# A change to a kernel

A Trainium2 kernel in raw Bass. Each change is traced through the code before it is run; then its result is given, and at the end why.

## The inputs

From the reference program:

~~~python
kernel_name = 'mk_prb_d2_jaxref_r8_25bf72'
~~~

The reference program's inputs, by name, type and shape:

~~~text
L0_attn_x: float32 [4, 256, 512]
L0_attn_Win: float32 [64, 512]
L0_attn_bin: float32 [64]
L0_attn_ln1_w: float32 [4, 64]
L0_attn_ln1_b: float32 [4, 64]
L0_attn_phz_re: float32 [4, 64]
L0_attn_phz_im: float32 [4, 64]
L0_attn_lc_re: float32 [4, 64]
L0_attn_lc_im: float32 [4, 64]
L0_attn_sc_lin: float32 [4, 64]
L0_attn_ln2_w: float32 [4, 64]
L0_attn_ln2_b: float32 [4, 64]
L0_attn_W1: float32 [4, 256, 64]
L0_attn_b1: float32 [4, 256]
L0_attn_W2: float32 [4, 64, 256]
L0_attn_b2: float32 [4, 64]
L0_attn_lnl_w: float32 [64]
L0_attn_lnl_b: float32 [64]
L0_attn_Wout: float32 [512, 64]
L0_attn_bout: float32 [512]
L0_ffn_gate_t: int32 [1792, 512]
L0_ffn_up_t: int32 [1792, 512]
L0_ffn_down_t: int32 [512, 1792]
L0_ffn_gate_s: float32 [1792]
L0_ffn_up_s: float32 [1792]
L0_ffn_down_s: float32 [512]
L1_attn_mask: int32 [512, 512]
L1_attn_weight: float32 [512, 512]
L1_attn_bias: float32 [512]
L1_ffn_U1: float32 [512, 128]
L1_ffn_V1: float32 [128, 2752]
L1_ffn_U2: float32 [1376, 128]
L1_ffn_V2: float32 [128, 512]
L1_ffn_b1: float32 [2752]
L1_ffn_b2: float32 [512]
~~~

## The kernel

This version passes the check below. Parts that the changes do not touch are left out, as marked.

~~~python
from contextlib import ExitStack
import concourse.bass as bass
from concourse import mybir
F32 = mybir.dt.float32
F32R = mybir.dt.float32r
F16 = mybir.dt.float16
I32 = mybir.dt.int32
ALU = mybir.AluOpType
ACT = mybir.ActivationFunctionType
AX = mybir.AxisListType
P = 128
NTOK, D = 1024, 512
NBLK = 2
BT = NTOK // NBLK
TPB = BT // P
KT = D // P
SEQ = 256
SPB = BT // SEQ
DEPTH, DIM, DFF = 4, 64, 256
FH = DFF // P
FF = 1792
FT = FF // P
INTER, RANK = 1376, 128
IT = -(-INTER // P)
MB = 32
EPS = 1e-5
NSTAGE = 6
UNITS = 3
RING = 6
DPIECES = 4
EARLY = (("ident", P), ("sign", 1), ("gate_s", FT), ("up_s", FT), ("re", DEPTH), ("im", DEPTH),
# ... lines 32 to 34 left out
LATE = (("win", KT * DIM), ("w2", DEPTH * FH * DIM), ("twoeye", DIM), ("blockones", P))
def columns(parts):
    at, n = {}, 0
    for name, width in parts:
        at[name] = n
        n += width
    return at, n
EARLY_AT, N_EARLY = columns(EARLY)
LATE_AT, N_LATE = columns(LATE)
def chunks_of(total):
    return [(c, min(c + D, total)) for c in range(0, total, D)]
V1_CHUNKS = chunks_of(2 * INTER)
U2_CHUNKS = chunks_of(IT * RANK)
def build_order():
    def ln_big(layer, b):
        return ([("stats", layer, b, t) for t in range(TPB)] + [("root", layer, b, 0, TPB)]
                + [("norm", layer, b, t) for t in range(TPB)])
    def chain(b):
        jobs = [(0, [("win", b), ("ln", b)]), (LN_SLOTS, [("scale", b)])]
        for l in range(DEPTH):
            jobs += [(1, [("t1", b, l)]), (1, [("scan", b, l)]), (SCAN_SLOTS, [("z", b, l), ("ln", b)]),
                     (LN_SLOTS, [("scale", b)]), (1, [("t3", b, l)]), (1, [("low", b)]),
                     (LOW_SLOTS, [("w1", b, l)]), (ACT_SLOTS, [("w2", b, l), ("ln", b)]),
                     (LN_SLOTS, [("scale", b)])]
        jobs += [(1, [("tf", b)]), (1, [("low", b)]), (LOW_SLOTS, [("wo", b, 0), ("wo", b, 1)]),
                 (1, [("wo", b, 2), ("wo", b, 3)])]
        return jobs
# ... lines 62 to 68 left out
    after = [[] for _ in slots]
# ... lines 70 to 75 left out
        after[up_at(0, f)].append(("cast", "down", f))
    for at, step in zip(LN_AT, ln_big(0, 1)):
        after[at].append(step)
    for i in range(GROWTHS):
        for part in range(4):
            after[GROW_AT[i] + (part if i == GROWTHS - 1 else 0)].append(("grow", i, part))
    after[GROW_AT[-1] + 3].append(("lower",))
    for t in range(TPB):
        after[XT_AT + XT_STEP * t].append(("xt", 1, t))
    for b in range(NBLK):
        after[XBIAS_AT[b]].append(("xbias", b))
    for i in range(DEPTH * DFF // D):
        after[W1_AT + i].append(("cast", "W1", i))
# ... lines 89 to 105 left out
        after[last[1] - WMASK_BEFORE + k].append(("wmask", k))
        after[min(last[1] + 1 + k, n_slots - 1)].append(("cast", "w", k))
    placed = [step for slot in after for step in slot]
    assert placed.index(("lower",)) < placed.index(("scan", 0, 0))
    order = [("seed",)]
    for t in range(TPB + 3):
        if t < TPB:
            order += [("stats", 0, 0, t), ("root", 0, 0, t, 1)]
        if 1 <= t <= TPB:
            order.append(("norm", 0, 0, t - 1))
        if 2 <= t <= TPB + 1:
            order.append(("xt", 0, t - 2))
        if 2 <= t <= 3:
            order.append(("cast", ("gate", "up")[t - 2], 0))
        if 3 <= t:
            order.append(("first", t - 3))
    order += [("cast", k, 1) for k in ("gate", "up")] + [("rows",)]
    ln1 = ln_big(1, 0)
    ln1_at = last[0] + LN1_AFTER
    stats_done = 0
# ... lines 126 to 161 left out
CHAIN_START = (3, 12)
LN_SLOTS, SCAN_SLOTS = 2, 3.3
LOW_SLOTS, ACT_SLOTS = 2, 2.6
LN_AT = (1, 2, 3, 3, 3, 5, 5, 6, 8)
XT_AT, XT_STEP = 5, 2
GROWTHS = SEQ.bit_length() - 1
POOL_GROWTHS = 6
GROW_AT = (0, 0, 0, 0, 0, 0, 3, 4)
W1_AT, WOUT_AT = 6, 31
XBIAS_AT = (12, 16)
ACT_UPS = 6
LN1_AFTER = 2
WMASK_BEFORE = 4
U1_BEFORE_END = 4
FILL_AT = 1
LAG = 3
YBIAS_AT = ((4, 5, 6, 7), (1, 3, 5, 7))
def cast_by_act(kind, i):
    return kind == "down" or i == 0 or (kind == "up" and 1 < i < ACT_UPS)
def place_psum(order):
    where, turns, n = {}, [0] * (RING + 2), 0
    open_bank = None
    def take(key, bank=None):
        nonlocal n
        if bank is None:
            n += n % RING == open_bank
            bank = n % RING
            n += 1
        turns[bank] += 1
        where[key] = (bank, turns[bank])
    for f in ("gate", "up"):
        take((f, 0, 0))
    for step in order:
        kind = step[0]
        if step[1:] == (0, 0) and kind in ("gate", "up"):
            continue
        if kind in ("xt", "yt", "t1", "t3", "tf", "wo", "maskones", "gate", "up", "u1"):
# ... lines 199 to 215 left out
def two_layers(nc: bass.Bass, x, gate, up, down, mask, weight, v1, u2, u1, v2, params, params2, wide64,
               rows, rows64, out):
    order = build_order()
    psum_at = place_psum(order)
    casts = [s[1:] for s in order if s[0] == "cast"]
# ... lines 221 to 223 left out
    source = {"gate": gate, "up": up, "down": down, "mask": mask, "w": weight}
    with ExitStack() as ctx:
        def sb(name, shape, dt=F32, at=ctx):
            return at.enter_context(nc.sbuf_tensor(name, shape, dt))
        def sem(name):
            return ctx.enter_context(nc.semaphore(name))
        def overlay(first, second):
            size = lambda group: sum(w * (2 if dt == F16 else 4) for _, w, dt in group)
            small, large = sorted((first, second), key=size)
            with ExitStack() as s:
                tiles = {n: s.enter_context(nc.sbuf_tensor(n, [P, w], dt)) for n, w, dt in small}
            tiles |= {n: ctx.enter_context(nc.sbuf_tensor(n, [P, w], dt)) for n, w, dt in large}
            return tiles
        X = sb("X", [P, NTOK // P, D])
        XN = sb("XN", [P, TPB, D])
        stage = sb("stage", [P, NSTAGE, D], I32)
        early, late = sb("early", [P, N_EARLY]), sb("late", [P, N_LATE])
# ... lines 241 to 259 left out
        mini = []
        for b in range(NBLK):
            mini += [(f"lno{b}", TPB * P, F32), (f"ymini{b}", BT, F32),
                     (f"yff{b}", FH * BT, F32)]
        r4 = overlay(mini + [("rot", DEPTH * 2 * (SEQ + 1), F32)],
                     [("Wh", KT * D, F32R), ("Wl", KT * D, F32R)])
        U1h, U1l = sb("U1h", [P, KT * RANK], F32R), sb("U1l", [P, KT * RANK], F32R)
        silu = sb("silu", [P, UNITS, BT])
# ... lines 268 to 273 left out
        root = [sb(f"root{i}", [P, TPB]) for i in range(NBLK + 1)]
        cen = sb("cen", [P, TPB, DIM])
        powers = sb("powers", [P, 2, TPB])
        pz = sb("pz", [P, 8, DEPTH])
        scan0 = sb("scan0", [P, DEPTH])
        rad = sb("rad", [P, DEPTH])
        msum = sb("msum", [P, KT * D // MB])
        m01 = sb("m01", [P, KT * D // MB])
        tile = lambda group, name, a: group[name][:].rearrange("p (a n) -> p a n", a=a)
        XT = tile(r0, "XT", KT)
        xh = [tile(r0, "xh0", KT), tile(r5, "xh1", KT)]
        xl = [tile(r0, "xl0", KT), tile(r5, "xl1", KT)]
        yh = [tile(r0, "yh0", KT), tile(r2, "yh1", KT)]
        yl = [tile(r0, "yl0", KT), tile(r2, "yl1", KT)]
        codes = {"gate": tile(r1, "gatew", FT), "up": tile(r1, "upw", FT), "down": tile(r3, "downw", FT)}
# ... lines 289 to 292 left out
        uscan = [r6[f"uscan{b}"][:] for b in range(NBLK)]
        xs = [r6[f"xs{b}"][:] for b in range(NBLK)]
        yff = [tile(r4, f"yff{b}", FH) for b in range(NBLK)]
        rot_t = r4["yff0"][:].rearrange("p (l c t) -> p l c t", l=DEPTH, c=2)
        rot = r4["rot"][:].rearrange("p (l c t) -> p l c t", l=DEPTH, c=2)
        Wh, Wl = tile(r4, "Wh", KT), tile(r4, "Wl", KT)
        split = {"U1": (U1h[:], U1l[:]), "V1": (r1["V1h"][:], r1["V1l"][:]),
                 "U2": (r5["U2h"][:], U2l[:]), "V2": (r3["V2h"][:], r3["V2l"][:]),
                 "w": (r4["Wh"][:], r4["Wl"][:]), "W1": (W1h[:], W1l[:]), "Wout": (Wouth[:], Woutl[:])}
        ph, pl = xs
        zh, zl = (r3[n][:] for n in ("zh", "zl"))
        def col(name, i=0, n=1):
            tile, at = (early, EARLY_AT[name]) if name in EARLY_AT else (late, LATE_AT[name])
            return tile[:, at + i:at + i + n]
# ... lines 307 to 309 left out
        DOWN_S, BOUT = range(2)
        bias = tile(r3, "bias", 2)
        banks = [ctx.enter_context(nc.psum_tensor(f"bank{i}", [P, D], F32)) for i in range(RING + 2)]
        h = [banks[RING + b][:, 0:TPB * DIM].rearrange("p (t d) -> p t d", t=TPB) for b in range(NBLK)]
        x_in = [sem(f"x_in{t}") for t in range(NTOK // P)]
        prm_in, late_in, bc_in, row64_in = sem("prm_in"), sem("late_in"), sem("bc_in"), sem("row64_in")
        bias_in = sem("bias_in")
        stage_in = [sem(f"stage_in{i}") for i in range(NSTAGE)]
        full = [sem(f"psum_full{i}") for i in range(RING + 2)]
        dve_chain, pool_chain = sem("dve_chain"), sem("pool_chain")
        xn_ready = sem("xn_ready")
        xt_hi, xt_lo = sem("xt_hi"), sem("xt_lo")
# ... lines 322 to 330 left out
        hid_hi, hid_lo = sem("hid_hi"), sem("hid_lo")
        h_full = [sem(f"h_full{b}") for b in range(NBLK)]
        ln_ready = [sem(f"ln_ready{b}") for b in range(NBLK)]
        y_ready = [sem(f"y_ready{b}") for b in range(NBLK)]
        z_ready = [sem(f"z_ready{b}") for b in range(NBLK)]
        ff_ready = [sem(f"ff_ready{b}") for b in range(NBLK)]
        size_ready, rad_ready = sem("size_ready"), sem("rad_ready")
        tables_ready = sem("tables_ready")
        p_hi, p_lo, z_hi, z_lo = sem("p_hi"), sem("p_lo"), sem("z_hi"), sem("z_lo")
        out_ready, out_done = sem("out_ready"), sem("out_done")
        down_read = sem("down_read")
# ... lines 342 to 346 left out
        root_ready = [sem(f"root_ready{i}") for i in range(NBLK + 1)]
        def wait_full(eng, key):
            bank, turn = psum_at[key]
            eng.wait_ge(full[bank], turn)
        def released(key):
            kind, b, *rest = key if len(key) > 1 else (*key, 0)
            at = b * TPB + (rest[0] if rest else 0) + 1
            return {
                "xt": lambda: (xt_hi, at),
                "yt": lambda: (yt_lo, at),
                "t1": lambda: (y_ready[b], 2 * rest[0] + 1),
                "t3": lambda: (y_ready[b], 2 * rest[0] + 2),
# ... lines 359 to 372 left out
        def wait_bank(pe, key):
            bank, turn = psum_at[key]
            if turn > 1:
                pe.wait_ge(*released(tenant[bank, turn - 1]))
        def bank_of(key):
            return banks[psum_at[key][0]]
        def full_of(key):
            return full[psum_at[key][0]]
        def landed(eng, cast):
            n = casts.index(cast)
            eng.wait_ge(stage_in[n % NSTAGE], 16 * (n // NSTAGE + 1))
        def wait_codes(eng, *cast):
            by = "act" if cast in ternary["act"] else "dve"
            eng.wait_ge(codes_ready[by], ternary[by].index(cast) + 1)
        def slot(cast):
            return casts.index(cast) % NSTAGE
        def chunk_range(kind, i):
            c0, c1 = {"V1": V1_CHUNKS, "U2": U2_CHUNKS}[kind][i] if kind in ("V1", "U2") else \
                (i * D, (i + 1) * D)
            return c0, c1
        def unit(b, f):
            return b * FT + f
        def unit1(b, i):
            return NBLK * FT + b * IT + i
        rows_of = lambda i: min(P, INTER - i * P)
        ln_count = 2 * DEPTH + 1
        def growth(eng, i, part):
            n = 1 << i
            known, grown, other = rot[:, :, :, 1:n + 1], rot[:, :, :, n + 1:2 * n + 1], rot_t[:, :, :, 0:n]
            if part < 2:
                nth = rot[:, :, part:part + 1, n:n + 1].to_broadcast([P, DEPTH, 2, n])
                return eng.tensor_tensor(other if part else grown, known, nth, ALU.mult)
            c = part - 2
            return eng.tensor_tensor(grown[:, :, c, :], grown[:, :, c, :], other[:, :, 1 - c, :],
                                     ALU.add if c else ALU.subtract)
        block = ctx.enter_context(nc.Block())
        @block.sync
        def _(sp):
            sp.dma_start(X[:, 0, :], x[0]).then_inc(x_in[0], 16)
            sp.dma_start(early[:], params).then_inc(prm_in, 16)
            def load(n):
                kind, i = casts[n]
                if n >= NSTAGE:
                    before = casts[n - NSTAGE]
                    if before[0] in codes:
                        wait_codes(sp, *before)
                    elif before in general:
                        sp.wait_ge(part_lo, general.index(before) + 1)
                    else:
                        sp.wait_ge(masked, before[1] + 1)
                if kind in ("V1", "U2", "W1", "Wout"):
                    c0, c1 = chunk_range(kind, i)
                    at = DEPTH * DFF if kind == "Wout" else 0
                    src = {"V1": v1, "U2": u2}.get(kind, wide64)[:, at + c0:at + c1]
                elif kind in ("U1", "V2"):
                    src, c0, c1 = (u1 if kind == "U1" else v2), 0, D
                else:
                    src, c0, c1 = source[kind][i], 0, D
                dst = stage[:, n % NSTAGE, 0:c1 - c0]
                if kind not in ("gate", "up", "down", "mask"):
                    dst = dst.bitcast(F32)
                sp.dma_start(dst, src).then_inc(stage_in[n % NSTAGE], 16)
            for t in range(1, TPB):
                sp.dma_start(X[:, t, :], x[t]).then_inc(x_in[t], 16)
            for n in range(4):
                load(n)
            sp.dma_start(tmp[:, 0:(DEPTH + 1) * DIM], rows64[0].partition_broadcast(P)).then_inc(row64_in, 16)
            sp.dma_start(late[:], params2).then_inc(late_in, 16)
            for t in range(TPB, 2 * TPB):
                sp.dma_start(X[:, t, :], x[t]).then_inc(x_in[t], 16)
            for n in range(4, 12):
                load(n)
            sp.dma_start(bc[:], rows[0:2].partition_broadcast(P)).then_inc(bc_in, 16)
            for n in range(12, len(casts)):
                load(n)
            wait_full(sp, ("down", 1, TPB - 1))
            sp.dma_start(bias, rows[2:4].partition_broadcast(P)).then_inc(bias_in, 16)
            for t in range(NTOK // P):
                sp.wait_ge(out_ready, t + 1)
                sp.dma_start(out[t], X[:, t, :]).then_inc(out_done, 16)
            sp.wait_ge(out_done, 16 * (NTOK // P))
        @block.tensor
        def _(pe):
            def transpose_tile(key, ready, count):
                wait_bank(pe, key)
                pe.wait_ge(ready, count)
                for k in range(KT):
                    mm = pe.transpose(bank_of(key)[:, k * P:(k + 1) * P],
                                      XN[:, key[2], k * P:(k + 1) * P], ident)
                mm.then_inc(full_of(key), 1)
            def three_passes(dst, lhs, rhs, first, last):
                pe.matmul(dst, lhs[0], rhs[0], start=first, stop=False)
                pe.matmul(dst, lhs[0], rhs[1], start=False, stop=False)
                return pe.matmul(dst, lhs[1], rhs[0], start=False, stop=last)
            def low_rank_down(b, i):
                n = unit1(b, i)
                pe.wait_ge(hid_lo, n + 1)
                if i == 0:
                    if b == 0:
                        pe.wait_ge(part_lo, general.index(("U2", 0)) + 1)
                        pe.wait_ge(ln_ready[0], ln_count)
                    else:
                        pe.wait_ge(z_lo, 1)
                if b == 0 and i * RANK // D > 0:
                    pe.wait_ge(part_lo, general.index(("U2", i * RANK // D)) + 1)
                K, c = rows_of(i), slice(i * RANK, (i + 1) * RANK)
                mm = three_passes(banks[RING][:], [w[0:K, c] for w in split["U2"]],
                                  [a[0:K, n % UNITS, :] for a in (acth, actl)], i == 0, i == IT - 1)
                return mm.then_inc(full[RING] if i == IT - 1 else act_used, 1)
            def add_row(b, i, first):
                pe.matmul(banks[RING + b][:, 0:TPB * DIM], onesr[:],
                          rowhl[:, i:i + 1, :].to_broadcast([P, TPB, DIM]),
                          start=first, stop=False, skip_group_check=True)
            def gate_up(key, c, f):
                kind, b = key[0:2]
                for k in range(KT):
                    w = codes[kind][:, f, k * P:(k + 1) * P]
                    pe.matmul(bank_of(key)[:, c], w, xh[b][:, k, c], start=(k == 0), stop=False)
                    mm = pe.matmul(bank_of(key)[:, c], w, xl[b][:, k, c], start=False, stop=(k == KT - 1))
                return mm
            pe.wait_ge(prm_in, 16)
            for step in order:
                kind = step[0]
                if kind in ("xt", "yt"):
                    layer = 0 if kind == "xt" else 1
                    transpose_tile(step, xn_ready, (layer * NBLK + step[1]) * TPB + step[2] + 1)
                elif kind == "win":
                    b = step[1]
                    pe.wait_ge(xt_hi, TPB * (b + 1))
                    pe.wait_ge(late_in, 16)
                    pe.wait_ge(row_ready, 1)
                    add_row(b, DEPTH, True)
                    for t in range(TPB):
                        for k in range(KT):
                            mm = pe.matmul(h[b][:, t, :], XT[:, k, t * P:(t + 1) * P], winT[:, k, :],
                                           start=False, stop=False, skip_group_check=True)
                    mm.then_inc(h_full[b], 1)
                elif kind in ("t1", "t3", "tf"):
                    b = step[1]
# ... lines 512 to 517 left out
                elif kind == "z":
                    _, b, l = step
                    pe.wait_ge(z_ready[b], l + 1)
                    for t in range(TPB):
                        mm = pe.matmul(h[b][:, t, :], ymini[b][:, t * P:(t + 1) * P], twoeye,
                                       start=False, stop=False, skip_group_check=True)
                    mm.then_inc(h_full[b], 1)
                elif kind == "w1":
                    _, b, l = step
                    pe.wait_ge(low_ready[b], l + 1)
                    pe.wait_ge(part_lo, general.index(("W1", ((l + 1) * DFF - 1) // D)) + 1)
                    for half in range(FH):
                        key = (*step, half)
# ... lines 531 to 618 left out
                elif kind == "attn":
                    _, b, t = step
                    wait_bank(pe, step)
                    if b == 0:
                        pe.wait_ge(part_lo, general.index(("w", KT - 1)) + 1)
                    if (b, t) == (0, 0):
                        pe.wait_ge(ln_ready[1], ln_count)
# ... lines 626 to 629 left out
                elif kind == "out":
                    _, b, t = step
                    pe.wait_ge(z_lo, b + 1)
                    pe.wait_ge(part_lo, general.index(("V2", 0)) + 1)
                    c = slice(t * P, (t + 1) * P)
                    key = ("attn", b, t)
# ... lines 636 to 638 left out
        def _(act):
            def hidden_hi(n):
                act.wait_ge(hid_ready, n + 1)
                if n < NBLK * FT:
                    if n == FT:
                        wait_full(act, ("down", 0, TPB - 1))
                    act.activation(hidh[:, n % FT, :], hid[:, n % UNITS, :], ACT.Copy).then_inc(hid_hi, 1)
                else:
                    b, i = divmod(n - NBLK * FT, IT)
                    K = rows_of(i)
                    if i >= UNITS:
                        act.wait_ge(act_used, b * (IT - 1) + i - UNITS + 1)
                    act.activation(acth[0:K, n % UNITS, :], hid[0:K, n % UNITS, :],
                                   ACT.Copy).then_inc(hid_hi, 1)
            act.wait_ge(prm_in, 16)
            for step in order:
                kind = step[0]
                if kind == "xt":
                    _, b, t = step
                    if b == 1 and t == 0:
                        act.wait_ge(h_full[0], 1)
                        act.wait_ge(xt_lo, TPB)
                    wait_full(act, step)
                    src = bank_of(step)[:].rearrange("p (k n) -> p k n", k=KT)
                    c = slice(t * P, (t + 1) * P)
                    act.activation(xh[b][:, :, c], src, ACT.Copy)
                    act.activation(XT[:, :, c], src, ACT.Copy).then_inc(xt_hi, 1)
                elif kind == "cast" and step[1:] in ternary["act"]:
                    _, what, i = step
                    landed(act, step[1:])
                    act.activation(codes[what][:, i, :], stage[:, slot(step[1:]), :],
                                   ACT.Copy).then_inc(codes_ready["act"], 1)
                elif kind == "seed":
                    act.wait_ge(size_ready, 1)
                    act.activation(rad[:], pz[:, 1, :], ACT.Tanh).then_inc(rad_ready, 1)
                elif kind == "yt":
                    _, b, t = step
                    wait_full(act, step)
                    src = bank_of(step)[:].rearrange("p (k n) -> p k n", k=KT)
                    act.activation(yh[b][:, :, t * P:(t + 1) * P], src, ACT.Copy).then_inc(yt_hi, 1)
                elif kind == "t1":
                    _, b, l = step
                    wait_full(act, step)
                    act.activation(ymini[b], bank_of(step)[:], ACT.Silu, bias=col("ln1_b", l),
                                   scale=col("ln1_w", l)).then_inc(y_ready[b], 1)
                elif kind in ("t3", "tf"):
                    b = step[1]
# ... lines 686 to 689 left out
                    act.activation(ymini[b][DIM:P, :], bank_of(step)[DIM:P, :], ACT.Identity,
                                   bias=c[DIM:P, :], scale=w[DIM:P, :]).then_inc(y_ready[b], 1)
                elif kind == "w1":
                    _, b, l = step
                    for half in range(FH):
                        key = (*step, half)
                        wait_full(act, key)
                        act.activation(yff[b][:, half, :], bank_of(key)[:], ACT.Silu,
                                       bias=col("b1", l * FH + half)).then_inc(ff_ready[b], 1)
                elif kind == "gate":
                    _, b, f = step
# ... lines 701 to 713 left out
                elif kind == "hidden":
                    _, b, i = step
                    n = unit1(b, i)
                    K = rows_of(i)
# ... lines 718 to 729 left out
        def _(dve):
            counts = {}
            def emit(ins, signal=dve_chain, hold=True):
                counts[id(signal)] = counts.get(id(signal), 0) + 1
                ins.then_inc(signal, 1)
                if hold:
                    dve.wait_ge(signal, counts[id(signal)])
            mini_norms = [0] * NBLK
            lows = [0] * NBLK
            for step in order:
                kind = step[0]
                if kind == "stats":
                    _, layer, b, t = step
                    n = b * TPB + t
                    if layer == 0:
                        dve.wait_ge(x_in[n], 16)
                    emit(dve.bn_stats(st[:, t, :], X[:, n, :]))
                    emit(dve.bn_aggr(mv[:, t, :], st[:, t, :]))
# ... lines 748 to 751 left out
                elif kind == "norm":
                    _, layer, b, t = step
                    n = b * TPB + t
                    dve.wait_ge(root_ready[NBLK], t + 1 if (layer, b) == (0, 0) else
                                TPB + layer * NBLK + b)
                    before = layer * NBLK + b - 1
                    if before >= 0:
                        wait_full(dve, ("yt" if before >= NBLK else "xt", before % NBLK, t))
                    emit(dve.tensor_scalar(XN[:, t, :], X[:, n, :], mv[:, t, 0:1], root[NBLK][:, t:t + 1],
                                           ALU.subtract, ALU.mult), xn_ready)
                elif kind == "xt":
                    _, b, t = step
                    dve.wait_ge(xt_hi, b * TPB + t + 1)
                    c = slice(t * P, (t + 1) * P)
                    emit(dve.tensor_tensor(xl[b][:, :, c], XT[:, :, c], xh[b][:, :, c], ALU.subtract), xt_lo)
                elif kind == "yt":
                    _, b, t = step
                    dve.wait_ge(yt_hi, b * TPB + t + 1)
                    c = slice(t * P, (t + 1) * P)
                    src = bank_of(step)[:].rearrange("p (k n) -> p k n", k=KT)
                    emit(dve.tensor_tensor(yl[b][:, :, c], src, yh[b][:, :, c].bitcast(F32),
                                           ALU.subtract), yt_lo)
                elif kind == "grow" and step[1] >= POOL_GROWTHS:
                    if step[1:] == (POOL_GROWTHS, 0):
                        dve.wait_ge(tables_ready, 1)
                    emit(growth(dve, *step[1:]), hold=step[2] % 2 == 1)
                elif kind == "rows":
                    n = (DEPTH + 1) * DIM
                    raw = tmp[:, 0:n].rearrange("p (l d) -> p l d", d=DIM)
                    dve.wait_ge(row64_in, 16)
                    emit(dve.tensor_copy(rowhl[:], raw))
                    emit(dve.tensor_tensor(rowhl[DIM:P, :, :], raw[DIM:P, :, :],
                                           rowhl[DIM:P, :, :].bitcast(F32), ALU.subtract), hold=False)
                    emit(dve.memset(onesr[:].bitcast(F32), 1.0 / DIM), row_ready)
                elif kind == "lower":
                    dve.wait_ge(tables_ready, 1)
                    emit(dve.tensor_copy(rot[DIM:P, :, 0, :], rot[DIM:P, :, 1, :]))
                elif kind == "ln":
                    b = step[1]
                    k = mini_norms[b]
                    mini_norms[b] += 1
                    dve.wait_ge(h_full[b], k + 1)
                    for t in range(TPB):
                        emit(dve.bn_stats(st[:, t, :], h[b][:, t, :]), hold=t == TPB - 1)
# ... lines 796 to 808 left out
                elif kind == "low":
                    b = step[1]
                    lows[b] += 1
                    dve.wait_ge(y_ready[b], 2 * lows[b] if lows[b] <= DEPTH else 2 * DEPTH + 1)
                    emit(dve.tensor_tensor(xs[b][DIM:P, :], ymini[b][DIM:P, :],
                                           xs[b][DIM:P, :].bitcast(F32), ALU.subtract), low_ready[b])
                elif kind == "scan":
                    _, b, l = step
                    y = ymini[b].rearrange("p (s t) -> p s t", s=SPB)
                    u = uscan[b].rearrange("p (s t) -> p s t", s=SPB)
                    turn = rot[:, l, 0, 0:SEQ].unsqueeze(1).to_broadcast([P, SPB, SEQ])
                    if l == 0:
                        dve.wait_ge(rad_ready, 1)
                    dve.wait_ge(y_ready[b], 2 * l + 1)
                    emit(dve.tensor_tensor(y, y, turn, ALU.mult))
                    for s in range(SPB):
                        emit(dve.tensor_tensor_scan(u[:, s, :], rad[:, l:l + 1].to_broadcast([P, SEQ]),
# ... lines 826 to 829 left out
                elif kind == "cast" and step[1:] not in ternary["act"]:
# ... lines 831 to 841 left out
                    else:
                        src = src.bitcast(F32)
                        if what == "V1":
                            wait_full(dve, ("up", 1, 2 * i + 1))
                        if what == "U2":
                            wait_full(dve, ("up", 1, FT - 1))
                        if what == "V2":
                            wait_full(dve, ("down", 1, TPB - 1))
# ... lines 850 to 889 left out
                elif kind == "hidden":
                    _, b, i = step
                    n = unit1(b, i)
                    K = rows_of(i)
# ... lines 894 to 912 left out
        def _(pool):
            done = [0]
            def link(ins):
                done[0] += 1
                ins.then_inc(pool_chain, 1)
                pool.wait_ge(pool_chain, done[0])
            link(pool.memset(powers[:, 0, :], -0.5))
            link(pool.memset(powers[:, 1, :], 0.5))
            rooted = [0] * NBLK + [0]
            def inverse_root(i, t=0, n=TPB):
                rooted[i] += 1
                pool.wait_ge(var_ready[i], rooted[i])
                pool.tensor_tensor(root[i][:, t:t + n], var[i][:, t:t + n], powers[:, 0, t:t + n],
                                   ALU.pow).then_inc(root_ready[i], 1)
            for step in order:
                kind = step[0]
                if kind == "seed":
                    re, im = col("re", 0, DEPTH), col("im", 0, DEPTH)
                    s2, size, inv, zero, re1, im1, c0, c1 = (pz[:, i, :] for i in range(8))
                    pool.wait_ge(prm_in, 16)
                    link(pool.tensor_tensor(s2, re, re, ALU.mult))
                    link(pool.tensor_tensor(c0, im, im, ALU.mult))
                    link(pool.tensor_tensor(s2, s2, c0, ALU.add))
                    pool.tensor_tensor(size, s2, powers[:, 1, :], ALU.pow).then_inc(size_ready, 1)
                elif kind == "grow" and step[1:] == (0, 0):
                    pool.wait_ge(size_ready, 1)
                    link(pool.tensor_scalar(zero, s2, 0.0, None, ALU.is_equal))
                    link(pool.tensor_tensor(re1, re, zero, ALU.add))
                    link(pool.tensor_tensor(zero, s2, zero, ALU.add))
                    link(pool.tensor_tensor(inv, zero, powers[:, 0, :], ALU.pow))
                    link(pool.tensor_scalar(im1, im, -1.0, None, ALU.mult))
                    link(pool.tensor_tensor(rot[:, :, 0, 1], re1, inv, ALU.mult))
                    link(pool.tensor_tensor(rot[:, :, 1, 1], im1, inv, ALU.mult))
                    link(pool.memset(rot[:, :, 0, 0:1], 1.0))
                    link(pool.memset(rot[:, :, 1, 0:1], 0.0))
                    link(pool.tensor_tensor(c0, rot[:, :, 0, 1], col("lc_p", 0, DEPTH), ALU.mult))
                    link(pool.tensor_scalar(c1, col("lc_q", 0, DEPTH), col("sign"), None, ALU.mult))
                    link(pool.tensor_tensor(c1, rot[:, :, 1, 1], c1, ALU.mult))
                    link(pool.tensor_tensor(scan0[:], c0, c1, ALU.add))
                if kind == "grow" and step[1] < POOL_GROWTHS:
                    if step[1:] == (POOL_GROWTHS - 1, 3):
                        growth(pool, *step[1:]).then_inc(tables_ready, 1)
                    else:
                        link(growth(pool, *step[1:]))
                elif kind == "root":
                    inverse_root(NBLK, *step[3:])
                elif kind == "ln":
                    inverse_root(step[1])
                elif kind == "xbias":
                    b = step[1]
                    pool.wait_ge(bc_in, 16)
                    for t in range(TPB):
                        n = b * TPB + t
                        pool.wait_ge(xn_ready, n + 1)
                        pool.tensor_tensor(X[:, n, :], X[:, n, :], bc[:, BOUT, :],
                                           ALU.add).then_inc(x_biased, 1)
                elif kind == "ybias":
                    n = step[1] * TPB + step[2]
# ... lines 971 to 973 left out
                    pool.wait_ge(xn_ready, NBLK * TPB + n + 1)
                    pool.tensor_tensor(X[:, n, :], X[:, n, :], bias[:, 0, :], ALU.add).then_inc(y_biased, 1)
                elif kind == "up":
                    n = unit(step[1], step[2])
                    pool.wait_ge(hid_hi, n + 1)
                    pool.tensor_tensor(hidl[:, n % FT, :], hid[:, n % UNITS, :], hidh[:, n % FT, :],
                                       ALU.subtract).then_inc(hid_lo, 1)
                elif kind == "hidden":
                    n = unit1(step[1], step[2])
                    K = rows_of(step[2])
                    pool.wait_ge(hid_hi, n + 1)
                    pool.tensor_tensor(actl[0:K, n % UNITS, :], hid[0:K, n % UNITS, :],
                                       acth[0:K, n % UNITS, :].bitcast(F32), ALU.subtract).then_inc(hid_lo, 1)
                elif kind == "wmask":
                    cast, nb = ("w", step[1]), D // MB
# ... lines 989 to 1000 left out
def kernel(**inputs):
# ... lines 1002 to 1005 left out
    A = {k[8:]: v for k, v in a.items() if k.startswith("L0_attn_")}
    tern = {k[7:]: v for k, v in a.items() if k.startswith("L0_ffn_")}
    low = {k[7:]: v for k, v in a.items() if k.startswith("L1_ffn_")}
    def tiles(m, n):
        return np.ascontiguousarray(m.reshape(n, P).T)
    def both(m):
        return np.concatenate([m.T, m.T])
    def inter(m):
        padded = np.zeros(IT * P, m.dtype)
        padded[:INTER] = m
        return tiles(padded, IT)
# ... lines 1017 to 1036 left out
    def codes_in(m):
        return m.reshape(FT, P, KT, P).transpose(0, 3, 2, 1).reshape(FT, P, D)
    arrays = {
# ... lines 1040 to 1050 left out
        "wide64": np.tile(np.concatenate([A["W1"].transpose(2, 0, 1).reshape(DIM, DEPTH * DFF),
# ... lines 1052 to 1057 left out
    for name, value in arrays.items():
        value = np.ascontiguousarray(value)
        feeds[f"in_{name}"] = value
        args.append(nc.dram_tensor(f"in_{name}", value.shape, mybir.dt.from_np(value.dtype),
                                   kind="ExternalInput").ap())
    out = nc.dram_tensor("out_x", (NTOK // P, P, D), F32, kind="ExternalOutput").ap()
# ... lines 1064 to 1067 left out
~~~

## The check

Each version is built for the chip and then run in the instruction-level simulator with its race detector on. The run must end, and the outputs must be finite and agree with the reference within bounds. A version can fail by a data race, a semaphore race, a deadlock, NaN or inf, wrong values, a read of memory that it has not written, or a refusal by the build. The simulator fills memory that was never written with NaN and refuses most reads of bytes that still belong to an earlier tile.

## Change 1, to the kernel above

~~~diff
--- before.py
+++ after.py
@@ -24,6 +24,7 @@
 IT = -(-INTER // P)
 MB = 32
 EPS = 1e-5
+FIRST_LOADS = 4
 NSTAGE = 6
 UNITS = 3
 RING = 6
@@ -76,12 +77,11 @@
         after[up_at(0, f)].append(("cast", "down", f))
     for at, step in zip(LN_AT, ln_big(0, 1)):
         after[at].append(step)
-    for i in range(GROWTHS):
-        for part in range(4):
-            after[GROW_AT[i] + (part if i == GROWTHS - 1 else 0)].append(("grow", i, part))
-    after[GROW_AT[-1] + 3].append(("lower",))
+    for l in range(DEPTH):
+        after[TABLE_AT[l]].append(("table", l))
     for t in range(TPB):
         after[XT_AT + XT_STEP * t].append(("xt", 1, t))
+        after[XT_AT + XT_STEP * t + 1].append(("xcopy", 1, t))
     for b in range(NBLK):
         after[XBIAS_AT[b]].append(("xbias", b))
     for i in range(DEPTH * DFF // D):
@@ -106,19 +106,22 @@
         after[last[1] - WMASK_BEFORE + k].append(("wmask", k))
         after[min(last[1] + 1 + k, n_slots - 1)].append(("cast", "w", k))
     placed = [step for slot in after for step in slot]
-    assert placed.index(("lower",)) < placed.index(("scan", 0, 0))
-    order = [("seed",)]
+    assert all(placed.index(("table", l)) < placed.index(("scan", 0, l)) for l in range(DEPTH))
+    order = []
     for t in range(TPB + 3):
         if t < TPB:
-            order += [("stats", 0, 0, t), ("root", 0, 0, t, 1)]
+            order += [("stats", 0, 0, t), ("root", 0, 0, t, 1), ("seed", t)]
         if 1 <= t <= TPB:
             order.append(("norm", 0, 0, t - 1))
         if 2 <= t <= TPB + 1:
             order.append(("xt", 0, t - 2))
-        if 2 <= t <= 3:
-            order.append(("cast", ("gate", "up")[t - 2], 0))
+        if 3 <= t:
+            order.append(("xcopy", 0, t - 3))
+        if t == 2:
+            order += [("cast", kind, 0) for kind in ("gate", "up")]
         if 3 <= t:
             order.append(("first", t - 3))
+    order += [("decay",)] + [("grow", i) for i in range(GROWTHS)] + [("turn",)]
     order += [("cast", k, 1) for k in ("gate", "up")] + [("rows",)]
     ln1 = ln_big(1, 0)
     ln1_at = last[0] + LN1_AFTER
@@ -164,9 +167,9 @@
 LOW_SLOTS, ACT_SLOTS = 2, 2.6
 LN_AT = (1, 2, 3, 3, 3, 5, 5, 6, 8)
 XT_AT, XT_STEP = 5, 2
+ROOTN = 16
 GROWTHS = SEQ.bit_length() - 1
-POOL_GROWTHS = 6
-GROW_AT = (0, 0, 0, 0, 0, 0, 3, 4)
+TABLE_AT = (3, 4, 6, 8)
 W1_AT, WOUT_AT = 6, 31
 XBIAS_AT = (12, 16)
 ACT_UPS = 6
@@ -261,7 +264,9 @@
         for b in range(NBLK):
             mini += [(f"lno{b}", TPB * P, F32), (f"ymini{b}", BT, F32),
                      (f"yff{b}", FH * BT, F32)]
-        r4 = overlay(mini + [("rot", DEPTH * 2 * (SEQ + 1), F32)],
+        r4 = overlay(mini + [("rot", DEPTH * SEQ, F32), ("rot_t", 2 * SEQ, F32),
+                             ("fine", DEPTH * 2 * (ROOTN + 1), F32), ("coarse", DEPTH * 2 * (ROOTN + 1), F32),
+                             ("turned", 2 * DEPTH * ROOTN, F32), ("prod", DEPTH * 2 * ROOTN, F32)],
                      [("Wh", KT * D, F32R), ("Wl", KT * D, F32R)])
         U1h, U1l = sb("U1h", [P, KT * RANK], F32R), sb("U1l", [P, KT * RANK], F32R)
         silu = sb("silu", [P, UNITS, BT])
@@ -277,6 +282,7 @@
         pz = sb("pz", [P, 8, DEPTH])
         scan0 = sb("scan0", [P, DEPTH])
         rad = sb("rad", [P, DEPTH])
+        warm = sb("warm", [P, 1])
         msum = sb("msum", [P, KT * D // MB])
         m01 = sb("m01", [P, KT * D // MB])
         tile = lambda group, name, a: group[name][:].rearrange("p (a n) -> p a n", a=a)
@@ -293,8 +299,11 @@
         uscan = [r6[f"uscan{b}"][:] for b in range(NBLK)]
         xs = [r6[f"xs{b}"][:] for b in range(NBLK)]
         yff = [tile(r4, f"yff{b}", FH) for b in range(NBLK)]
-        rot_t = r4["yff0"][:].rearrange("p (l c t) -> p l c t", l=DEPTH, c=2)
-        rot = r4["rot"][:].rearrange("p (l c t) -> p l c t", l=DEPTH, c=2)
+        rot = r4["rot"][:].rearrange("p (l t) -> p l t", l=DEPTH)
+        rot_t = r4["rot_t"][:].rearrange("p (a t) -> p a t", a=2)
+        fine, coarse = (r4[n][:].rearrange("p (l t c) -> p l t c", l=DEPTH, c=2) for n in ("fine", "coarse"))
+        turned = r4["turned"][:].rearrange("p (e l t) -> p e l t", e=2, l=DEPTH)
+        prod = r4["prod"][:].rearrange("p (l a t c) -> p l a t c", l=DEPTH, a=2, c=2)
         Wh, Wl = tile(r4, "Wh", KT), tile(r4, "Wl", KT)
         split = {"U1": (U1h[:], U1l[:]), "V1": (r1["V1h"][:], r1["V1l"][:]),
                  "U2": (r5["U2h"][:], U2l[:]), "V2": (r3["V2h"][:], r3["V2l"][:]),
@@ -335,7 +344,8 @@
         z_ready = [sem(f"z_ready{b}") for b in range(NBLK)]
         ff_ready = [sem(f"ff_ready{b}") for b in range(NBLK)]
         size_ready, rad_ready = sem("size_ready"), sem("rad_ready")
-        tables_ready = sem("tables_ready")
+        tables_ready, table_ready = sem("tables_ready"), sem("table_ready")
+        xt_copied = sem("xt_copied")
         p_hi, p_lo, z_hi, z_lo = sem("p_hi"), sem("p_lo"), sem("z_hi"), sem("z_lo")
         out_ready, out_done = sem("out_ready"), sem("out_done")
         down_read = sem("down_read")
@@ -352,7 +362,7 @@
             kind, b, *rest = key if len(key) > 1 else (*key, 0)
             at = b * TPB + (rest[0] if rest else 0) + 1
             return {
-                "xt": lambda: (xt_hi, at),
+                "xt": lambda: (xt_copied, at),
                 "yt": lambda: (yt_lo, at),
                 "t1": lambda: (y_ready[b], 2 * rest[0] + 1),
                 "t3": lambda: (y_ready[b], 2 * rest[0] + 2),
@@ -396,20 +406,17 @@
             return NBLK * FT + b * IT + i
         rows_of = lambda i: min(P, INTER - i * P)
         ln_count = 2 * DEPTH + 1
-        def growth(eng, i, part):
-            n = 1 << i
-            known, grown, other = rot[:, :, :, 1:n + 1], rot[:, :, :, n + 1:2 * n + 1], rot_t[:, :, :, 0:n]
-            if part < 2:
-                nth = rot[:, :, part:part + 1, n:n + 1].to_broadcast([P, DEPTH, 2, n])
-                return eng.tensor_tensor(other if part else grown, known, nth, ALU.mult)
-            c = part - 2
-            return eng.tensor_tensor(grown[:, :, c, :], grown[:, :, c, :], other[:, :, 1 - c, :],
-                                     ALU.add if c else ALU.subtract)
+        def outer(eng, l, part, work):
+            n = [P, ROOTN, ROOTN]
+            dst = rot[:, l, :].rearrange("p (a c) -> p a c", a=ROOTN)
+            tmp_ = rot_t[:, work, :].rearrange("p (a c) -> p a c", a=ROOTN)
+            if part == 2:
+                return eng.tensor_tensor(dst, dst, tmp_, ALU.add)
+            return eng.tensor_tensor(tmp_ if part else dst, turned[:, part, l, :].unsqueeze(2).to_broadcast(n),
+                                     fine[:, l, 0:ROOTN, part].unsqueeze(1).to_broadcast(n), ALU.mult)
         block = ctx.enter_context(nc.Block())
         @block.sync
         def _(sp):
-            sp.dma_start(X[:, 0, :], x[0]).then_inc(x_in[0], 16)
-            sp.dma_start(early[:], params).then_inc(prm_in, 16)
             def load(n):
                 kind, i = casts[n]
                 if n >= NSTAGE:
@@ -432,15 +439,13 @@
                 if kind not in ("gate", "up", "down", "mask"):
                     dst = dst.bitcast(F32)
                 sp.dma_start(dst, src).then_inc(stage_in[n % NSTAGE], 16)
-            for t in range(1, TPB):
+            for t in range(TPB):
                 sp.dma_start(X[:, t, :], x[t]).then_inc(x_in[t], 16)
-            for n in range(4):
-                load(n)
             sp.dma_start(tmp[:, 0:(DEPTH + 1) * DIM], rows64[0].partition_broadcast(P)).then_inc(row64_in, 16)
             sp.dma_start(late[:], params2).then_inc(late_in, 16)
             for t in range(TPB, 2 * TPB):
                 sp.dma_start(X[:, t, :], x[t]).then_inc(x_in[t], 16)
-            for n in range(4, 12):
+            for n in range(FIRST_LOADS, 12):
                 load(n)
             sp.dma_start(bc[:], rows[0:2].partition_broadcast(P)).then_inc(bc_in, 16)
             for n in range(12, len(casts)):
@@ -498,7 +503,7 @@
                     transpose_tile(step, xn_ready, (layer * NBLK + step[1]) * TPB + step[2] + 1)
                 elif kind == "win":
                     b = step[1]
-                    pe.wait_ge(xt_hi, TPB * (b + 1))
+                    pe.wait_ge(xt_copied, TPB * (b + 1))
                     pe.wait_ge(late_in, 16)
                     pe.wait_ge(row_ready, 1)
                     add_row(b, DEPTH, True)
@@ -650,25 +655,34 @@
                         act.wait_ge(act_used, b * (IT - 1) + i - UNITS + 1)
                     act.activation(acth[0:K, n % UNITS, :], hid[0:K, n % UNITS, :],
                                    ACT.Copy).then_inc(hid_hi, 1)
+            act.dma_start(early[:], params).then_inc(prm_in, 16)
+            for n in range(FIRST_LOADS):
+                kind, i = casts[n]
+                act.dma_start(stage[:, n, :], source[kind][i]).then_inc(stage_in[n], 16)
+            act.wait_ge(pool_chain, 1)
+            act.activation(warm[:], powers[:, 0, 0:1], ACT.Silu)
             act.wait_ge(prm_in, 16)
             for step in order:
                 kind = step[0]
                 if kind == "xt":
                     _, b, t = step
-                    if b == 1 and t == 0:
-                        act.wait_ge(h_full[0], 1)
-                        act.wait_ge(xt_lo, TPB)
                     wait_full(act, step)
                     src = bank_of(step)[:].rearrange("p (k n) -> p k n", k=KT)
                     c = slice(t * P, (t + 1) * P)
-                    act.activation(xh[b][:, :, c], src, ACT.Copy)
-                    act.activation(XT[:, :, c], src, ACT.Copy).then_inc(xt_hi, 1)
+                    act.activation(xh[b][:, :, c], src, ACT.Copy).then_inc(xt_hi, 1)
+                elif kind == "xcopy":
+                    _, b, t = step
+                    if b == 1 and t == 0:
+                        act.wait_ge(h_full[0], 1)
+                    act.wait_ge(xt_lo, b * TPB + t + 1)
+                    src = bank_of(("xt", b, t))[:].rearrange("p (k n) -> p k n", k=KT)
+                    act.activation(XT[:, :, t * P:(t + 1) * P], src, ACT.Copy).then_inc(xt_copied, 1)
                 elif kind == "cast" and step[1:] in ternary["act"]:
                     _, what, i = step
                     landed(act, step[1:])
                     act.activation(codes[what][:, i, :], stage[:, slot(step[1:]), :],
                                    ACT.Copy).then_inc(codes_ready["act"], 1)
-                elif kind == "seed":
+                elif kind == "decay":
                     act.wait_ge(size_ready, 1)
                     act.activation(rad[:], pz[:, 1, :], ACT.Tanh).then_inc(rad_ready, 1)
                 elif kind == "yt":
@@ -763,7 +777,8 @@
                     _, b, t = step
                     dve.wait_ge(xt_hi, b * TPB + t + 1)
                     c = slice(t * P, (t + 1) * P)
-                    emit(dve.tensor_tensor(xl[b][:, :, c], XT[:, :, c], xh[b][:, :, c], ALU.subtract), xt_lo)
+                    src = bank_of(step)[:].rearrange("p (k n) -> p k n", k=KT)
+                    emit(dve.tensor_tensor(xl[b][:, :, c], src, xh[b][:, :, c], ALU.subtract), xt_lo)
                 elif kind == "yt":
                     _, b, t = step
                     dve.wait_ge(yt_hi, b * TPB + t + 1)
@@ -771,10 +786,10 @@
                     src = bank_of(step)[:].rearrange("p (k n) -> p k n", k=KT)
                     emit(dve.tensor_tensor(yl[b][:, :, c], src, yh[b][:, :, c].bitcast(F32),
                                            ALU.subtract), yt_lo)
-                elif kind == "grow" and step[1] >= POOL_GROWTHS:
-                    if step[1:] == (POOL_GROWTHS, 0):
-                        dve.wait_ge(tables_ready, 1)
-                    emit(growth(dve, *step[1:]), hold=step[2] % 2 == 1)
+                elif kind == "table" and step[1] == 0:
+                    dve.wait_ge(tables_ready, 1)
+                    for part in range(3):
+                        emit(outer(dve, 0, part, 0), hold=part > 0)
                 elif kind == "rows":
                     n = (DEPTH + 1) * DIM
                     raw = tmp[:, 0:n].rearrange("p (l d) -> p l d", d=DIM)
@@ -783,9 +798,6 @@
                     emit(dve.tensor_tensor(rowhl[DIM:P, :, :], raw[DIM:P, :, :],
                                            rowhl[DIM:P, :, :].bitcast(F32), ALU.subtract), hold=False)
                     emit(dve.memset(onesr[:].bitcast(F32), 1.0 / DIM), row_ready)
-                elif kind == "lower":
-                    dve.wait_ge(tables_ready, 1)
-                    emit(dve.tensor_copy(rot[DIM:P, :, 0, :], rot[DIM:P, :, 1, :]))
                 elif kind == "ln":
                     b = step[1]
                     k = mini_norms[b]
@@ -816,9 +828,11 @@
                     _, b, l = step
                     y = ymini[b].rearrange("p (s t) -> p s t", s=SPB)
                     u = uscan[b].rearrange("p (s t) -> p s t", s=SPB)
-                    turn = rot[:, l, 0, 0:SEQ].unsqueeze(1).to_broadcast([P, SPB, SEQ])
+                    turn = rot[:, l, :].unsqueeze(1).to_broadcast([P, SPB, SEQ])
                     if l == 0:
                         dve.wait_ge(rad_ready, 1)
+                    elif b == 0:
+                        dve.wait_ge(table_ready, l)
                     dve.wait_ge(y_ready[b], 2 * l + 1)
                     emit(dve.tensor_tensor(y, y, turn, ALU.mult))
                     for s in range(SPB):
@@ -926,34 +940,57 @@
                                    ALU.pow).then_inc(root_ready[i], 1)
             for step in order:
                 kind = step[0]
-                if kind == "seed":
+                if kind == "seed" and step[1] == 0:
                     re, im = col("re", 0, DEPTH), col("im", 0, DEPTH)
                     s2, size, inv, zero, re1, im1, c0, c1 = (pz[:, i, :] for i in range(8))
                     pool.wait_ge(prm_in, 16)
                     link(pool.tensor_tensor(s2, re, re, ALU.mult))
                     link(pool.tensor_tensor(c0, im, im, ALU.mult))
                     link(pool.tensor_tensor(s2, s2, c0, ALU.add))
-                    pool.tensor_tensor(size, s2, powers[:, 1, :], ALU.pow).then_inc(size_ready, 1)
-                elif kind == "grow" and step[1:] == (0, 0):
-                    pool.wait_ge(size_ready, 1)
                     link(pool.tensor_scalar(zero, s2, 0.0, None, ALU.is_equal))
+                elif kind == "seed" and step[1] == 1:
                     link(pool.tensor_tensor(re1, re, zero, ALU.add))
                     link(pool.tensor_tensor(zero, s2, zero, ALU.add))
                     link(pool.tensor_tensor(inv, zero, powers[:, 0, :], ALU.pow))
+                elif kind == "seed" and step[1] == 2:
+                    pool.tensor_tensor(size, s2, powers[:, 1, :], ALU.pow).then_inc(size_ready, 1)
                     link(pool.tensor_scalar(im1, im, -1.0, None, ALU.mult))
-                    link(pool.tensor_tensor(rot[:, :, 0, 1], re1, inv, ALU.mult))
-                    link(pool.tensor_tensor(rot[:, :, 1, 1], im1, inv, ALU.mult))
-                    link(pool.memset(rot[:, :, 0, 0:1], 1.0))
-                    link(pool.memset(rot[:, :, 1, 0:1], 0.0))
-                    link(pool.tensor_tensor(c0, rot[:, :, 0, 1], col("lc_p", 0, DEPTH), ALU.mult))
+                    link(pool.tensor_tensor(fine[:, :, 1, 0], re1, inv, ALU.mult))
+                    link(pool.tensor_tensor(fine[:, :, 1, 1], im1, inv, ALU.mult))
+                elif kind == "seed":
+                    for start in (fine, coarse):
+                        link(pool.memset(start[:, :, 0, 0:1], 1.0))
+                        link(pool.memset(start[:, :, 0, 1:2], 0.0))
+                    link(pool.tensor_tensor(c0, fine[:, :, 1, 0], col("lc_p", 0, DEPTH), ALU.mult))
                     link(pool.tensor_scalar(c1, col("lc_q", 0, DEPTH), col("sign"), None, ALU.mult))
-                    link(pool.tensor_tensor(c1, rot[:, :, 1, 1], c1, ALU.mult))
+                    link(pool.tensor_tensor(c1, fine[:, :, 1, 1], c1, ALU.mult))
                     link(pool.tensor_tensor(scan0[:], c0, c1, ALU.add))
-                if kind == "grow" and step[1] < POOL_GROWTHS:
-                    if step[1:] == (POOL_GROWTHS - 1, 3):
-                        growth(pool, *step[1:]).then_inc(tables_ready, 1)
-                    else:
-                        link(growth(pool, *step[1:]))
+                elif kind == "grow":
+                    half, i = divmod(step[1], GROWTHS // 2)
+                    table, n = (fine, coarse)[half], 1 << i
+                    if half == 1 and i == 0:
+                        link(pool.tensor_copy(coarse[:, :, 1, :], fine[:, :, ROOTN, :]))
+                    both = [P, DEPTH, 2, 2 * n]
+                    known = table[:, :, 1:n + 1, :].rearrange("p l t c -> p l (t c)").unsqueeze(2).to_broadcast(both)
+                    nth = table[:, :, n, :].unsqueeze(3).to_broadcast(both)
+                    link(pool.tensor_tensor(prod[:, :, :, 0:n, :].rearrange("p l a t c -> p l a (t c)"),
+                                            known, nth, ALU.mult))
+                    link(pool.tensor_tensor(table[:, :, n + 1:2 * n + 1, 0], prod[:, :, 0, 0:n, 0],
+                                            prod[:, :, 1, 0:n, 1], ALU.subtract))
+                    link(pool.tensor_tensor(table[:, :, n + 1:2 * n + 1, 1], prod[:, :, 0, 0:n, 1],
+                                            prod[:, :, 1, 0:n, 0], ALU.add))
+                elif kind == "turn":
+                    link(pool.tensor_copy(turned[0:DIM, 0], coarse[0:DIM, :, 0:ROOTN, 0]))
+                    link(pool.tensor_scalar(turned[0:DIM, 1], coarse[0:DIM, :, 0:ROOTN, 1], -1.0, None, ALU.mult))
+                    link(pool.tensor_copy(turned[DIM:P, 0], coarse[DIM:P, :, 0:ROOTN, 1]))
+                    pool.tensor_copy(turned[DIM:P, 1], coarse[DIM:P, :, 0:ROOTN, 0]).then_inc(tables_ready, 1)
+                elif kind == "table" and step[1] > 0:
+                    pool.wait_ge(tables_ready, 1)
+                    if step[1] > 1:
+                        pool.wait_ge(table_ready, step[1] - 1)
+                    for part in range(2):
+                        link(outer(pool, step[1], part, 1))
+                    outer(pool, step[1], 2, 1).then_inc(table_ready, 1)
                 elif kind == "root":
                     inverse_root(NBLK, *step[3:])
                 elif kind == "ln":
~~~

### Trace

1. Hunks in order.
- `FIRST_LOADS = 4`.
- Schedule: `grow`/`lower` leave the slots, `table` steps go in at `TABLE_AT`, `xcopy` goes one slot after each block-1 `xt`. The prologue gains `seed t`, `xcopy`, `decay`, eight `grow`, `turn`.
- `r4`: `rot` shrinks; `rot_t`, `fine`, `coarse`, `turned`, `prod` get their own tiles. New tile `warm`. New semaphores `table_ready`, `xt_copied`.
- `released("xt")` and `win` now use `xt_copied`. `outer` replaces `growth`.
- SP: `early` and loads 0..3 move to the ScalarE queue.
- ScalarE: warm-up Silu, `xt` split into `xt` and `xcopy`.
- VectorE: `xl` reads the PSUM bank, table 0, a `table_ready` wait in `scan`.
- GpSimd: seed in four parts, `grow`, `turn`, tables 1..3.

2. Space. In floats per partition, `mini` is 2×(512+512+1024) = 4096. The old `rot` was 2056, so 6152 floats against `Wh`+`Wl` = 4096. The new group is 4096+1024+512+136+136+128+256 = 6288, which is 544 bytes more, plus `warm`. The total cannot be formed, since lines 241 to 259 are left out; the growth is small.

3. Moved loads. With the prologue printed, `casts[0..3]` = gate 0, up 0, gate 1, up 1, all keys of `source`, all int32 into `stage[:, n, :]`, with `stage_in[n]` += 16. `landed` waits for 16·1 on the same semaphores. SP resumes at n = 4; load 6 reuses slot 0 only after `wait_codes` of cast 0, which follows `landed`. `prm_in` is incremented before ScalarE's own `wait_ge(prm_in, 16)`, so there is no self-block.

4. Warm-up. `act.wait_ge(pool_chain, 1)` precedes the read of `powers[:, 0, 0:1]`. Could a later increment meet that wait? GpSimd itself waits for `pool_chain >= 1` before its second memset, so value 1 is the first memset alone. `warm` is never read.

5. The `xt` bank, block 0. TensorE fills it and increments `full`. ScalarE reads it into `xh` and signals `xt_hi` t+1. VectorE waits for `xt_hi`, reads the bank (its one PSUM input) and signals `xt_lo`. ScalarE waits `xt_lo >= b*TPB+t+1`, reads again and signals `xt_copied`. The Trainium skill, PSUM, says two engines on one bank and quadrant collide even when both only read; here the three reads are chained by semaphores, and `wait_bank` releases on the last one.

6. Ring deadlock? gate(0,0) and up(0,0) take banks 0 and 1 first. The printed list gives xt(0,0..3) the next banks, 2..5. Each `xcopy(b,t)` follows `xt(b,t)` on ScalarE by one trip or slot: block 1 has `xt` at 5, 7, 9, 11 and `xcopy` at 6, 8, 10, 12. For six other tiles to be taken within one slot is not shown by any printed line; the slot contents and the rest of `place_psum` are left out. `xcopy(1,0)` waits `h_full[0] >= 1` at slot 6, later than the old place at slot 5, with `win(0)` at chain start 3.

7. Dropped wait `xt_lo >= TPB`. It protected `XT` from VectorE's read, and VectorE no longer reads `XT`. The remaining reader, `win(0)`, is covered by `h_full[0]`; `win(1)` waits `xt_copied >= 8`.

8. Seeds. TPB = 4 gives seeds 0..3; `else` catches 3. The old `pool.wait_ge(size_ready, 1)` is gone. In seed 2, `size = pow(s2, powers[:,1,:])` is unlinked. Its inputs were written by linked instructions, and no later GpSimd instruction writes `s2`, `size` or `powers`. Only ScalarE reads `size`, after `size_ready`. `zero` is overwritten in seed 1 after the linked `re1` read. `inverse_root` calls in between touch `root`, `var` and read `powers` only.

9. Growth. `divmod(step, 4)`: n = 1, 2, 4, 8. Entry 1 comes from seed 2, entry 0 from seed 3. n=1 writes entry 2, n=2 writes 3..4, n=4 writes 5..8, n=8 writes 9..16 of 17. `prod` has 256 floats, l=4, a=2, c=2, so t = 8, enough for `0:8`. `prod[a,t,c] = nth[a]·known[t,c]`. Real part: `prod[0,.,0] − prod[1,.,1]` = re·re − im·im. Imaginary part: `prod[0,.,1] + prod[1,.,0]`. Both are right. `coarse[1] = fine[16]`, so `coarse[a] = z^(16a)`. Every step is linked. `both` here is local to the GpSimd function. The patterns have three free dimensions.

10. Turn and outer. `rot[a·16+c] = turned0[a]·fine_re[c] + turned1[a]·fine_im[c]`. Partitions 0..63: Cre·Fre − Cim·Fim = Re z^(16a+c). Partitions 64..127: Cim·Fre + Cre·Fim = Im. That equals the old `lower` result, real above and imaginary below, for t = 0..255. The four writes cover all of `turned`; three are linked and the last carries `tables_ready`.

11. Table 0 on VectorE. Part 0 (unheld) writes `rot[:,0]`; part 1 writes `rot_t[:,0]` and is held until `dve_chain` reaches a count that includes part 0. Part 2 reads both and is held. `scan(0,0)` comes later by the assert. `scan0` from seed 3 precedes `tables_ready` through the links. Both inputs start at partition 0.

12. Tables 1..3 on GpSimd share `rot_t[:,1]`. Table l=2 part 1 overwrites what l=1 part 2 read; `pool.wait_ge(table_ready, step[1] - 1)` closes that. Counts run 1, 2, 3, and `scan(0,l)` waits for l. Block 1's scans follow on the same VectorE queue, the chain starting at 12 against 3. GpSimd's table steps themselves wait on nothing from VectorE.

13. Other uses of `rot`. Lines 826 to 829 of `scan` are left out. `rot` loses a dimension, so any further use there would matter; only `turn` is printed. The overlay with `Wh`/`Wl`: their writers (cast `w`) are left out. The new tiles' last GpSimd access precedes `table_ready` 3, which VectorE waits for at `scan(0,3)`, and GpSimd's own later work passes links. `rot_t` no longer aliases `yff0`, which removes a hazard.

14. The assert `table l` before `scan(0,l)`: scan(0,0) lands near slot 3+2+1+1 = 7 against table slot 3, and later scans lie about 16 slots apart, against slots 4, 6, 8.

15. Weighing. No printed line yields a race, an unwritten read or a wrong value. The riskiest new access is VectorE's read of the `xt` bank between two ScalarE reads, closed by `dve.wait_ge(xt_hi, ...)`, `act.wait_ge(xt_lo, b * TPB + t + 1)` and the release on `xt_copied`. Residual risk lies in the delayed bank release and the small space growth, both dependent on omitted lines. The forecast is a pass.

Verdict before the run: it passes the check (chance of passing: 77 in 100).

### Result

The version failed with a data race.

~~~text
RaceCondition: Serialization hazard (Pool instruction with Q7 core 0 reading SBUF partitions 64-79 then Pool instruction with Q7 core 4 reading SBUF partitions 64-79): the earlier instruction is Pool instruction #59 and engine Pool is only synchronized with Pool instructions through #58 when the current instruction issues; two Q7 cores both reading, or both writing, the same 16 SBUF partitions at the same time can corrupt data and hang the Pool engine (seen on trn2 hardware). Make the Pool engine wait for the earlier instruction's completion before it issues the current one.
Earlier instruction:
I-3775 :  PL TensorCopy wait:S[pool_chain]>=48 out=[dt.float32@turned_set+8256:[[128, 64], [1, 64]]] in=[dt.float32@coarse_set+8704:[[136, 64], [34, 4], [2, 16]]]  update:S[tables_ready]++1
Current instruction:
I-3777 :  PL TensorTensor wait:S[hid_hi]>=1 out=[dt.float16@hidl_set:[[7168, 128], [1, 512]]] in=[dt.float32@hid_set:[[1536, 128], [1, 512]], dt.float16@hidh_set:[[7168, 128], [1, 512]]] op=AluOpType.subtract  update:S[hid_lo]++1
~~~

## Trying a fix

The earlier instruction, I-3775, is the last TensorCopy of `turn`, into `turned[DIM:P, 1]`. Its pool_chain>=48 recounts as 2 memsets, 4+3+3+8 seed links, 25 growth links and 3 `turn` links. It signals only `tables_ready` and nothing makes GpSimd wait for it. Its operands start at partition 64, so Q7 core 0 reads 64-79. The current instruction, I-3777, is the `hidl` subtract of `up`. It starts at partition 0, so core 4 reads 64-79, and its hid_hi>=1 does not cover the copy. The change set this off with that unlinked copy. GpSimd must wait for the copy before any other compute. The wait in `table` comes too late, so it belongs directly after the copy. The other upper-half copy is linked and preceded by a linked instruction; the other printed GpSimd operands start at partition 0.

~~~diff
--- before.py
+++ after.py
@@ -985,4 +985,5 @@
                     link(pool.tensor_copy(turned[DIM:P, 0], coarse[DIM:P, :, 0:ROOTN, 1]))
                     pool.tensor_copy(turned[DIM:P, 1], coarse[DIM:P, :, 0:ROOTN, 0]).then_inc(tables_ready, 1)
+                    pool.wait_ge(tables_ready, 1)
                 elif kind == "table" and step[1] > 0:
                     pool.wait_ge(tables_ready, 1)
~~~

The wait puts the upper-half copy before every later GpSimd instruction, so the cores' shares no longer overlap in time. `tables_ready` has this one increment, already issued, so no cycle or count changes and no space is added. The first 4096 floats of the `r4` group match `Wh` and `Wl`, leaving the new tables outside that overlay. The remaining risk is a later fault hidden by this early stop, likely in the bank order or omitted lines. A pass is expected. Chance of passing: 88 in 100.

The patched version passed the check.

The run confirms that the wait after the last `turn` copy is enough for this check; the patched version was not run on a chip. The patch cures the fault and gives up only the overlap of that copy with the next GpSimd work. The cause's "nothing makes GpSimd wait for it" is too wide: `table` 1 waits on `tables_ready`, only later.

## Why change 1 failed

The message gives the rule: two Q7 cores may not both read, or both write, the same 16 partitions at once. Here the two instructions read different tiles. The Trainium skill, GPSIMD Engine Reference, agrees that consecutive Pool instructions are no barrier between cores. Before the change, the unlinked `tables_ready` growth started at partition 0 over all 128, and `lower`'s half-partition copy ran on VectorE. The corruption and hangs reported on trn2 put a chip at risk too.

The trace in hindsight. Step 10 reached the line and closed it on coverage: "The four writes cover all of `turned`; three are linked and the last carries `tables_ready`." It looked at who uses `turned` and not at the next instruction on the same queue. The printed code showed what was needed: the `DIM:P` copies now run on GpSimd, and the `up` branch waits only on `hid_hi`. Step 15's "No printed line yields a race" was therefore false. Step 13's "GpSimd's own later work passes links" was false too: the printed `up`, `hidden`, `xbias` and `root` branches issue their instructions without `link`. It ranked the `xt` bank reads as the riskiest access; those lines stand unchanged in the patched version, which passed.

Steps 2 and 9 miscount `prod`: `DEPTH * 2 * ROOTN` is 4×2×16 = 128 floats, not 256. The new group is therefore 6160 floats, 8 floats or 32 bytes more than before, not 544 bytes. Step 9's t = 8 is right, because 128/(4×2×2) = 8. None of this bears on the failure.

Step 14 holds as an estimate: later scans lie 3.3+2+1+1+2+2.6+2+1+1 = 15.9 slots apart, which matches its 16, and 7 for the first scan holds, though the slot rounding is left out.

To carry over. The Q7 cores are counted from each instruction's start partition, so two GpSimd compute instructions with different starts, such as `DIM:P` and all 128, can put two cores on the same 16 partitions. Where both read or both write those partitions, or one reads what the other wrote, check that GpSimd itself has waited for the earlier one's completion before it issues the later one. This holds in either order and even when the two touch different tiles. An increment that only another engine waits for is not enough by itself.
